# A change to a kernel

A Trainium2 kernel in Tile. Each change is traced through the code before it is run; then its result is given, and at the end why.

## The inputs

From the reference program:

~~~python
kernel_name = 'mk_recurrent_d2_jaxref_r4_2f8faf'
~~~

The reference program's inputs, by name, type and shape:

~~~text
L0_attn_x: float32 [2, 2048, 256]
L0_attn_qkv_w: float32 [256, 768]
L0_attn_qkv_b: float32 [768]
L0_attn_rq_w: float32 [256, 64]
L0_attn_rq_b: float32 [64]
L0_attn_rkv_w: float32 [256, 128]
L0_attn_rkv_b: float32 [128]
L0_attn_rout_w: float32 [64, 256]
L0_attn_rout_b: float32 [256]
L0_attn_out_w: float32 [256, 256]
L0_attn_out_b: float32 [256]
L0_attn_gl_w: float32 [16, 1]
L0_attn_gr_w: float32 [16, 1]
L0_ffn_Wr: float32 [8, 256]
L0_ffn_W1: float32 [8, 256, 1024]
L0_ffn_b1: float32 [8, 1024]
L0_ffn_Wo: float32 [1024, 256]
L0_ffn_bo: float32 [256]
L0_ffn_gamma: float32 [256]
L0_ffn_beta: float32 [256]
L1_attn_ln1_g: float32 [256]
L1_attn_ln1_b: float32 [256]
L1_attn_w_qkv: float32 [256, 768]
L1_attn_b_qkv: float32 [768]
L1_attn_w_out: float32 [256, 256]
L1_attn_b_out: float32 [256]
L1_attn_ln2_g: float32 [256]
L1_attn_ln2_b: float32 [256]
L1_attn_w1: float32 [256, 1024]
L1_attn_b1: float32 [1024]
L1_attn_w2: float32 [1024, 256]
L1_attn_b2: float32 [256]
L1_ffn_wqkv: float32 [2, 256, 1536]
L1_ffn_q_scale: float32 [2, 64]
L1_ffn_k_scale: float32 [2, 64]
L1_ffn_wo: float32 [2, 512, 256]
L1_ffn_ln_g: float32 [2, 256]
L1_ffn_ln_b: float32 [2, 256]
L1_ffn_w1: float32 [2, 256, 1364]
L1_ffn_b1: float32 [2, 1364]
L1_ffn_w2: float32 [2, 682, 256]
L1_ffn_b2: float32 [2, 256]
~~~

## The kernel

This version passes the check below. Parts that the changes do not touch are left out, as marked.

~~~python
from contextlib import ExitStack
import concourse.bass as bass
import concourse.tile as tile
from concourse import mybir
from concourse._compat import with_exitstack
F32 = mybir.dt.float32
AF = mybir.ActivationFunctionType
ALU = mybir.AluOpType
AX = mybir.AxisListType
P = 128
B, S, D = 2, 2048, 256
NT = B * S // P
TPB = S // P
GT = 4
GW = GT * P
NG = NT // GT
GPB = NG // B
E, FF = 8, 1024
I32 = mybir.dt.int32
FT = NT + E - 1
# ... lines 21 to 25 left out
def kernel_body(ctx: ExitStack, tc: tile.TileContext, io: dict, col: dict):
# ... lines 27 to 29 left out
    def sb(pool, shape, tag, bufs=None):
# ... lines 31 to 51 left out
    ati = const.tile([P, NT], I32, name="ati", tag="ati")
# ... lines 53 to 64 left out
    def ln_rsqrt(rs, mv, eps):
        n = mv.shape[1]
        nc.gpsimd.tensor_scalar(rs, mv[:, :, 1], eps, 1.0, ALU.add, ALU.mult)
        nc.gpsimd.tensor_tensor(rs, rs, nhalf[:, 0:n], ALU.pow)
    def normalize(out, in_, mv, rs, i):
        nc.vector.tensor_scalar(out, in_, mv[:, i, 0:1], rs[:, i : i + 1], ALU.subtract, ALU.mult)
    def in_turn(*lanes):
        order = []
        for i, (a, b, lane) in enumerate(lanes):
            total, at = sum(w for w, _ in lane), 0.0
            for w, do in lane:
                order.append((a + (b - a) * (at + w / 2) / total, i, len(order), do))
                at += w
        for _, _, _, do in sorted(order, key=lambda x: x[:3]):
            do()
    def soften(pr, sc, mask, mn):
        nc.vector.tensor_tensor_reduce(pr, sc, mask, 1.0, CAP, ALU.add, ALU.min, mn)
    def weigh16(pool, q, kT, bi, nk, mask, zs, blk, more=None):
        banks = [bank("s") for _ in range(4)]
# ... lines 84 to 139 left out
    def sums():
        return [bank("acc").rearrange("p (b q) -> p b q", q=P) for _ in range(2)]
# ... lines 142 to 146 left out
    def divided(pool, aT, rz):
# ... lines 148 to 152 left out
        for e in range(2):
            h = slice(64 * e, 64 * e + 64)
            nc.vector.tensor_tensor(
# ... lines 156 to 158 left out
                ALU.mult,
            )
        return o
    def project_q(hT, w, q, bq, c):
        mm = bank("s")
# ... lines 164 to 166 left out
        be, bo = bq
        nc.scalar.activation(q[:, :, 0, :], m3, AF.Identity, bias=be[:, c : c + 1], scale=cc("even"))
        nc.vector.tensor_scalar(q[:, :, 1, :], m3, cc("odd"), bo[:, c : c + 1], ALU.mult, ALU.add)
    def project_k(hT, w, kT, bk, c):
        mm = bank("s")
# ... lines 172 to 180 left out
        mm = bank("s")[:, 0 : 2 * P].rearrange("p (b n) -> p b n", b=2)
# ... lines 182 to 194 left out
    def masked_biases(pool, name):
        be = sb(pool, [P, 2], "bqe", 1)
        bo = sb(pool, [P, 2], "bqo", 1)
        b = cols[:, col[name] : col[name] + 2]
        nc.vector.tensor_scalar(be, b, cc("even"), None, ALU.mult)
        nc.vector.tensor_scalar(bo, b, cc("odd"), None, ALU.mult)
# ... lines 201 to 209 left out
        mm = bank("s")[:, 0:D]
# ... lines 211 to 229 left out
    stream = sb(res, [P, NT * D], "stream")
    G = stream.rearrange("p (n d) -> p n d", d=D)
# ... lines 232 to 237 left out
    def rotation_rows(rw, row):
        w = row.rearrange("p (a h d) -> p a h d", a=2, h=2)
        nc.vector.tensor_copy(rw[:, 0:2, :, :], w)
        nc.vector.tensor_scalar(rw[:, 2:4, 0, :], w[:, :, 1, :], -1.0, None, ALU.mult)
# ... lines 242 to 250 left out
    def group(r):
        return slice((r % NG) * GT, (r % NG) * GT + GT)
# ... lines 253 to 258 left out
    def shift(pool, what, r, x, t0=0, nt=GT):
        xs, h = shifted_rows(pool, what, r), x[:, :, P:D]
        b = t0 + nt
        c = min(b, GT - 1)
        nc.sync.dma_start(xs[1:113, t0:b, :], h[0:112, t0:b, :])
        nc.sync.dma_start(xs[113:128, t0:b, :], h[112:127, t0:b, :])
        if t0 < c:
            nc.sync.dma_start(xs[0:1, t0 + 1 : c + 1, :], h[127:128, t0:c, :])
        if b == GT and r % GPB < GPB - 1:
            nc.sync.dma_start(shifted_rows(pool, what, r + 1)[0:1, 0, :], h[127:128, GT - 1, :])
    def gate_head(r):
        x = G[:, group(r), :]
        lane = []
        if r < NG:
# ... lines 273 to 285 left out
            def product(t):
                nc.gpsimd.tensor_tensor(d["sg"][:, t, :], d["sg"][:, t, :], d["yg"][:, t, :], ALU.mult)
# ... lines 288 to 323 left out
    def gate_branch(next_head):
        NR, NM = 2 * NG, 2 * NT
# ... lines 326 to 353 left out
        def weigh64(qT, kT, blk, nk):
            banks = [bank("s") for _ in range(2)]
# ... lines 356 to 394 left out
        x1s, tiles, scores, turns, accs, outs = {}, {}, {}, {}, {}, {}
# ... lines 396 to 414 left out
        def prepare(m):
            l, r, t = m // NT, m // GT, m % GT
            d = tiles[m] = {}
            def begin():
# ... lines 419 to 421 left out
                nc.gpsimd.tensor_tensor(tab, bc(b, 2, [P, 4, 2, 32]), rw[l], ALU.mult)
# ... lines 423 to 452 left out
            def cross(hf):
                if not hf:
                    d["r2"] = sb(pools["scr"], [P, 2, 8, DH], "scr", 5)
                nc.gpsimd.tensor_tensor(
# ... lines 457 to 459 left out
                    ALU.mult,
# ... lines 461 to 468 left out
            def straight():
                nc.vector.tensor_tensor(
# ... lines 471 to 473 left out
                    ALU.mult,
# ... lines 475 to 477 left out
            def scale():
                nc.vector.tensor_tensor(d["sq"], d["sq"], bc(d["inv"], 3, [P, 2, 8, DH]), ALU.mult)
# ... lines 480 to 499 left out
        def sum_block(i):
            n, blk = i // 2, i % 2
            if not blk:
                accs[n] = [
                    bank("acc")[:, 0 : 4 * (DH + 1)].rearrange("p (b u d) -> p b u d", b=2, u=2) for _ in range(2)
# ... lines 505 to 507 left out
        def divide(n):
# ... lines 509 to 514 left out
            for w in range(2):
                nc.vector.tensor_tensor(
                    o[:, :, :, w, :], acc[w][:, :, :, 0:DH], bc(rz[:, w, :, :], 3, [P, 2, 2, DH]), ALU.mult
# ... lines 518 to 534 left out
        def project_tile(n):
# ... lines 536 to 538 left out
            for c in range(4):
                nc.tensor.matmul(
                    mm[:, 0:D],
                    lhsT=oT[:, c // 2, c % 2, :, :].rearrange("p b q -> p (b q)"),
                    rhs=wo[n // NT][:, c, :],
# ... lines 544 to 548 left out
            nc.vector.tensor_tensor(x1s[r][:, t, :], mm[:, 0:D], G[:, n % NT, :], ALU.add)
            if n == NT - 1:
# ... lines 551 to 553 left out
        def finish(n):
            return [(0.5, lambda: divide(n)), (0.5, lambda: turn_out(n)), (1, lambda: project_tile(n))]
        def attention(r):
            lane = []
            for i in range(2 * GT * r, 2 * GT * (r + 1)):
                n, odd = i // 2 - 1, i % 2
                def small(i=i, odd=odd):
                    if i + 1 < 2 * NM:
                        score(i + 1)
                    sum_block(i)
                    if odd and i + 1 < 2 * NM:
                        divide(i // 2)
                lane += [(1, lambda i=i: turn_weights(i)), (1, lambda: None), (1.5, small)]
# ... lines 567 to 571 left out
        def forward(r, t0=0, nt=GT):
            d = {}
            l, g = r // NG, r % NG
            ts, w = range(t0, t0 + nt), nt * P
            def begin():
                d["x1"] = x1s[r]
                shift(pe, "xs_b", r, d["x1"], t0, nt)
                d["mv"] = sb(pe, [P, GT, 2], "f_mv", 2)
                d["rs"] = sb(pe, [P, GT], "f_rs", 2)
                d["h2"] = sb(pe, [P, GT, P], "h2", 1)
# ... lines 582 to 584 left out
            def norm(t):
                xs = shifted["xs_b", r]
                normalize(d["h2"][:, t, :], d["x1"][:, t, 0:P], d["mv"], d["rs"], t)
                normalize(xs[:, t, :], xs[:, t, :], d["mv"], d["rs"], t)
            def turn(c):
                tp = bank("tp")
                for i, t in enumerate(ts):
                    nc.tensor.transpose(
                        tp[:, i * P : (i + 1) * P], shifted["xs_b", r][:, t, :] if c else d["h2"][:, t, :], ident
# ... lines 594 to 597 left out
                else:
                    nc.vector.tensor_scalar(out, tp[:, 0:w], cc(f"d_lg{l}", c), cc(f"d_lb{l}", c), ALU.mult, ALU.add)
            def widen(cs):
# ... lines 601 to 610 left out
                for c in cs:
# ... lines 612 to 618 left out
                    nc.vector.scalar_tensor_tensor(
                        d["u"][0:n, c, 0:w], linear, cc(f"d_b1a{l}", c, n), ge[0:n], ALU.add, ALU.mult
                    )
            def narrow(t):
                x1, i = d["x1"][:, t, :], t - t0
# ... lines 624 to 633 left out
                nc.vector.tensor_tensor(G[:, g * GT + t, :], mm[:, 0:D], x1, ALU.add)
            lane = [(0.1, begin), (3, lambda: None)]
            lane += [(0.7, lambda t=t: moments(t)) for t in ts]
            lane += [(1, lambda: ln_rsqrt(d["rs"][:, t0 : t0 + nt], d["mv"][:, t0 : t0 + nt, :], 1e-5))]
            lane += [(0.5, lambda: None)]
            lane += [(0.7, lambda t=t: norm(t)) for t in ts]
            lane += [(0.7, lambda c=c: turn(c)) for c in range(2)] + [(0.5, lambda: None)]
            lane += [(3.4, lambda c=c: widen(range(c, c + 2))) for c in range(0, HC, 2)]
            if r % NG == NG - 1:
                lane.append((0, (lambda: load_w1(1)) if r < NG else load_c_w1))
            lane += [(2.6, lambda t=t: narrow(t)) for t in ts]
            if l:
                gg = G[:, g * GT + t0 : g * GT + t0 + nt, :]
                lane.append((0.5, lambda: nc.scalar.activation(gg, gg, AF.Silu)))
            if r % NG == NG - 1:
                lane.append((0, (lambda: load_w2(1)) if r < NG else load_c_w2))
# ... lines 650 to 653 left out
        lanes = []
        for r in range(NR):
            lanes.append((r, r + 1, attention(r)))
            ahead = [prepare(m) for m in range(GT * r + 2, min(GT * r + GT + 2, NM))]
            if r == NG - 1:
                ahead.insert(2, [(0, lambda: load_wqkv(1)), (4, lambda: rotation_rows(rw[1], row1)), (4, lambda: None)])
# ... lines 660 to 662 left out
            lanes.append((r, r + (1 if r < NR - 1 else 0.5), sum(ahead, [])))
            if r < NR - 1:
                head = next_head if not r else gate_head(r + 1)
                lanes.append((r - 0.2 if r and r + 1 < NG else r, r + (0.45 if r else 0.35), head))
            if r < NR - 2:
                lanes.append((r + 1.25, r + 2.65, forward(r)) if r < NR - 3 else (r + 1.25, r + 2.35, forward(r)))
        return [prepare(m) for m in range(2)], begin, lanes, forward(NR - 2), [step for _, step in finish(NM - 1)], forward(NR - 1)
    ctx.enter_context(tc.manual_schedule(engines=ordered))
    with ExitStack() as l0_ctx:
        def pool(name, bufs, side, ctx=l0_ctx):
# ... lines 673 to 676 left out
        oh = sb(l0, [P, NT, E], "oh")
# ... lines 678 to 683 left out
        cst_r = sb(ph, [P, GT, D], "sg", 1).rearrange("p t d -> p (t d)")[:, 0 : 2 * (NT * E + E)]
# ... lines 685 to 689 left out
        for g in range(NG):
            xn.append(sb(xp, [P, GT, D], "xn", NG))
# ... lines 692 to 711 left out
        before = cst_a[:, 520:648]
        starts = cst_a[:, 648 : 648 + NT]
        places = cst_a[:, 648 + NT : 648 + NT + 64]
        along, number = (cst_a[:, 648 + NT + 64 + a :][:, 0:n] for a, n in ((0, P), (P, NT)))
# ... lines 716 to 719 left out
        nc.vector.tensor_scalar(brq[:, 0:1], cc("a_brq"), cc("even"), None, ALU.mult)
        nc.vector.tensor_scalar(brq[:, 1:2], cc("a_brq"), cc("odd"), None, ALU.mult)
        logits = [bank("acc") for _ in range(2)]
        def prep(g):
# ... lines 724 to 731 left out
            def scales():
                ln_rsqrt(d["rs"], d["mv"], 1e-5)
                nc.gpsimd.tensor_tensor(d["off"], d["mv"][:, :, 0], d["rs"], ALU.mult)
                nc.gpsimd.tensor_scalar(d["off"], d["off"], -1.0, 0.0, ALU.mult, ALU.add)
# ... lines 736 to 764 left out
        def choose(half):
            ts = slice(half * NT // 2, (half + 1) * NT // 2)
            o, shape = oh[:, ts, :], [P, NT // 2, E]
            lg = logits[half].rearrange("p (t n) -> p t n", n=32)[:, :, 0:E]
            mx = sb(l0, [P, NT // 2], "mx", 2)
            nc.vector.tensor_reduce(mx, lg, AX.X, ALU.max)
            nc.vector.tensor_tensor(o, lg, bc(mx, 2, shape), ALU.is_equal)
            nc.vector.tensor_tensor(o, o, bc(desc, 1, shape), ALU.mult)
# ... lines 773 to 775 left out
        def route():
# ... lines 777 to 791 left out
            def ranks():
                mm = bank("s")
                n = NT * E
# ... lines 795 to 801 left out
                d["rank"] = sb(xr, [P, NT, E], "rank")
# ... lines 803 to 805 left out
            def ends():
                need = sb(xr, [P, E, NT], "need")
                nc.vector.tensor_tensor(need, bc(d["total"], 2, [P, E, NT]), bc(starts, 1, [P, E, NT]), ALU.is_gt)
                ends = [sb(xr, [P, E], f"ends{i}") for i in range(2)]
                nc.vector.tensor_reduce(ends[0], need, AX.X, ALU.add)
                tiles = sb(xr, [P, E], "tiles")
                nc.vector.tensor_copy(tiles, ends[0])
                k, b = 1, 0
                while k < E:
                    nc.vector.tensor_copy(ends[1 - b][:, 0:k], ends[b][:, 0:k])
                    nc.vector.tensor_tensor(ends[1 - b][:, k:E], ends[b][:, k:E], ends[b][:, 0 : E - k], ALU.add)
                    k, b = 2 * k, 1 - b
                d["end"], first = ends[b], ends[1 - b]
                nc.vector.tensor_tensor(first, d["end"], tiles, ALU.subtract)
                nc.vector.tensor_scalar(first, first, float(P), None, ALU.mult)
                d["first"] = first
# ... lines 822 to 829 left out
            def places_of():
                row = d["rank"]
                nc.vector.tensor_tensor(row, row, bc(d["first"], 1, [P, NT, E]), ALU.add)
                nc.vector.tensor_tensor(row, row, oh, ALU.mult)
                at, f, p = (sb(xr, [P, NT], n) for n in ("at", "f", "p"))
                nc.vector.tensor_reduce(at, row, AX.X, ALU.add)
                nc.vector.tensor_scalar(f, at, 1.0 / P, -0.5 + 0.5 / P, ALU.mult, ALU.add)
                nc.vector.tensor_scalar(f, f, 1.5 * 2.0**23, None, ALU.add)
                nc.vector.tensor_scalar(f, f, -1.5 * 2.0**23, None, ALU.add)
                nc.vector.tensor_scalar(p, f, -float(P), None, ALU.mult)
# ... lines 840 to 842 left out
            def tokens_of(g):
                if not g:
                    d["mm"] = bank("s")[:, 0:P]
                    d["pair"] = sb(xr, [P, 64], "pair")
                    nc.gpsimd.tensor_tensor(d["pair"], ident[:, 0:64], ident[:, 64:P], ALU.add)
                ts = slice(g * GT, (g + 1) * GT)
                one = sb(xr, [P, GT, P], "one", 3)
                nc.vector.tensor_tensor(
                    one, bc(d["p"][:, ts], 2, [P, GT, P]), bc(along, 1, [P, GT, P]), ALU.is_equal
                )
                num = sb(xr, [P, GT, 64], "num", 3)
                for t in range(GT):
                    n = g * GT + t
                    nc.vector.tensor_scalar(
                        num[:, t, :], places, d["f"][:, n : n + 1], number[:, n : n + 1], ALU.is_equal, ALU.mult
                    )
                for t in range(GT):
                    h = t % 2
                    nc.tensor.matmul(
# ... lines 862 to 865 left out
                        stop=(g == NG - 1 and t >= GT - 2),
                    )
            def sources():
                both = sb(xr, [P, P], "both")
                nc.vector.tensor_copy(both, d["mm"])
                mm = bank("s")[:, 0:64]
                nc.tensor.matmul(mm, lhsT=both, rhs=d["pair"], start=True, stop=True)
# ... lines 873 to 875 left out
            lane += [(1, f) for f in (counts, ranks, ends, experts_of, places_of)]
            return lane + [(0.7, lambda g=g: tokens_of(g)) for g in range(NG)] + [(0.5, sources)]
# ... lines 878 to 901 left out
        def expert(i):
# ... lines 903 to 915 left out
            def first():
# ... lines 917 to 935 left out
            def second(half):
# ... lines 937 to 948 left out
            def end():
                y = d["y"]
                normalize(y, y, d["mv"], d["rs"], 0)
                nc.gpsimd.tensor_tensor(y, y, late["gamma"], ALU.mult)
                nc.gpsimd.tensor_tensor(y, y, late["beta"], ALU.add)
                nc.sync.dma_start(ysort[i * P : (i + 1) * P, :], y)
            return begin, first, lambda: second(0), lambda: second(1), end
# ... lines 956 to 970 left out
        groups, values, zss, accs, scores, turns, outs, ends = {}, {}, {}, {}, {}, {}, {}, {}
        def head(g):
            d = groups[g] = {}
# ... lines 974 to 976 left out
            def begin():
# ... lines 978 to 983 left out
                if gi:
                    nc.gpsimd.tensor_copy(d["kT"][:, :, 0:P], groups[g - 1]["kT"][:, :, GW:])
                    nc.gpsimd.tensor_copy(d["pooled"], groups[g - 1]["pooled"])
                    nc.gpsimd.tensor_copy(d["rk"], groups[g - 1]["rk"])
# ... lines 988 to 994 left out
            def latent_queries():
# ... lines 996 to 1007 left out
                nc.vector.tensor_scalar(rq[:, :, 1, :], mm, cc("odd"), brq[:, 1:2], ALU.mult, ALU.add)
            def latent_keys():
# ... lines 1010 to 1033 left out
                nc.vector.scalar_tensor_tensor(d["rv"], mm[:, 0:32], 1.0 / 32, brv, ALU.mult, ALU.add)
# ... lines 1035 to 1041 left out
        def score_latent(n, banks):
            g, t = n // GT, n % GT
            rq, rk = groups[g]["rq"], groups[g]["rk"]
# ... lines 1045 to 1069 left out
        def scale_latent(n):
# ... lines 1071 to 1073 left out
            nc.vector.tensor_tensor(pr, pr, bc(zl, 3, [P, 2, 2, 64]), ALU.mult)
        def turn_latent(n):
            pr, _ = scores.pop(("latent", n))
# ... lines 1077 to 1083 left out
        def total_latent(n):
            accs[n] = sums()
            pt, rv = turns.pop(("latent", n)), groups[n // GT]["rv"]
# ... lines 1087 to 1097 left out
        def score(i):
# ... lines 1099 to 1101 left out
            d = groups[n // GT]
# ... lines 1103 to 1114 left out
        def latent_out(n):
            d = outs[n] = {}
            def take():
                d["latT"] = sb(pa, [64, 2, 64], "latT")
                for v in range(2):
# ... lines 1120 to 1122 left out
                    first, second = (cols[h, col[name] : col[name] + 1] for name in ("first", "second"))
                    nc.scalar.activation(lat, acc[:, :, 0, :], AF.Copy, scale=first)
                    nc.vector.scalar_tensor_tensor(lat, acc[:, :, 1, :], second, lat, ALU.mult, ALU.add)
            def spread():
# ... lines 1127 to 1144 left out
                nc.gpsimd.tensor_tensor(d["g2"], rem, bc(gr, 1, [P, 16, 16]), ALU.mult)
            return take, spread
        def finish(n):
            d = outs[n]
            def take():
# ... lines 1150 to 1154 left out
            def divide():
                d["o"] = divided(pa, d["aT"], zss.pop(n))
            lo = lambda: d["o"].rearrange("p b v s d -> p (b v s) d")
            def weigh():
                d["g1"] = sb(pa, [P, 16, 16], "g1")
                nc.gpsimd.tensor_tensor(d["g1"], lo(), bc(gl, 1, [P, 16, 16]), ALU.mult)
# ... lines 1161 to 1166 left out
            def mix():
                nc.vector.tensor_scalar(d["gate"], d["gate"], 1.0, None, ALU.add)
                nc.vector.reciprocal(d["gate"], d["gate"])
                nc.vector.tensor_tensor(lo(), lo(), bc(d["gate"], 2, [P, 16, 16]), ALU.mult)
                nc.gpsimd.tensor_tensor(lo(), lo(), d["rem"], ALU.add)
            def back():
# ... lines 1173 to 1178 left out
            return [take, divide, weigh, gate, mix, back, out]
        def attention(g):
            lane = []
            none = lambda: None
            for n in range(GT * g, GT * (g + 1)):
                divide, weigh, gate, mix, back, out = ends[n - 1] if n else [none] * 6
                take_latent, spread = latent_out(n)
                take, *ends[n] = finish(n)
                ahead = [none] * 3
                if n + 1 < NT:
                    ahead = [lambda f=f, n=n: f(n + 1) for f in (scale_latent, turn_latent, project_values)]
                def small(i, before):
                    turn(i, 1)
                    for f in before:
                        f()
                    if i + 2 < 2 * NT:
                        score(i + 2)
                    total(i)
                first, second = (lambda i=i: turn(i, 0) for i in (2 * n, 2 * n + 1))
                latent = [lambda n=n: total_latent(n), take_latent]
                lane += [(1, first), (1.2, none), (0.8, divide), (0.3, weigh), (0.5, none)]
                lane += [(2.4, lambda n=n, latent=latent: small(2 * n, latent)), (0.3, gate), (1, none), (0.6, spread), (2, none)]
                lane += [(1, second), (0.3, ahead[0]), (0.3, mix), (1.7, none)]
                lane += [(2.4, lambda n=n: small(2 * n + 1, [])), (0.5, take), (0.7, none), (0.6, ahead[2]), (0.7, none)]
                lane += [(0.4, back), (0.7, none), (0.3, ahead[1]), (0.7, none), (0.5, out), (0.5, none)]
            return lane
        in_turn(*((0.25 * g, 0.25 * g + 1.5, prep(g)) for g in range(NG)), (2.3, 2.4, [(1, lambda: choose(0))]))
        ahead = [lambda: project_values(0), lambda: score(0), lambda: score(1)]
        in_turn((0, 1, route()), (0.85, 1.25, head(0)), (1.2, 1.4, [(1, f) for f in ahead]))
# ... lines 1208 to 1211 left out
        weight = sum(w for w, _ in flow) / sum(shares)
# ... lines 1213 to 1215 left out
            pools["tiles"] = tiles_ctx.enter_context(tc.tile_pool(name="tiles", bufs=2, side="right"))
# ... lines 1217 to 1221 left out
        for g in range(NG):
            lanes = [(0, 1, attention(g))]
            if g < NG - 1:
                lanes.append((0.05, 0.75, head(g + 1)))
            share, due = [], due + weight * shares[g]
            while flow and (due > 0 or g == NG - 1):
                due -= flow[0][0]
                share.append(flow.pop(0))
            if g == NG - 1:
                share.append((0.1, experts_done))
            if share:
                lanes.append((0, shares[g] if g == NG - 1 else 1, share))
            if g == NG - 2:
                lanes.append((0.5, 1, [(1, lambda: load_wqkv(0)), (1, load_rotation)]))
            if g == NG - 1:
                first, second = first_tiles
                (_, fetch), *rest = gate_head(0)
                lanes += [(0.02, 0.04, [(1, fetch), (1, lambda: rotation_rows(rw0, row0))])]
                at = shares[g]
                lanes += [(at, 0.62, rest), (0.64, 1, next_head[:AHEAD])]
                lanes += [(0.66, 0.96, first), (0.85, 1.2, second)]
                lanes.append((1, 1.2, [(1, lambda i=i: ends[NT - 1][i]()) for i in range(6)]))
            in_turn(*lanes)
    wd = ctx.enter_context(tc.tile_pool(name="wd", bufs=1, side="left"))
    pe = ctx.enter_context(tc.tile_pool(name="pe", bufs=2, side="left"))
    def main_branch(open_pc):
        pc = None
        bout = b2 = bv = bq = zero_v = None
        def constants():
            nonlocal bout, b2, bv, bq, zero_v
            t = sb(pe, [P, TPB - GT, 4, 32], "base", 1).rearrange("p n a d -> p (n a d)")
            nc.sync.dma_start(t[:, 0:512], io["rows_c"].to_broadcast([P, 512]))
# ... lines 1254 to 1263 left out
        groups, values, zss, accs, scores, turns, outs, ends = {}, {}, {}, {}, {}, {}, {}, {}
# ... lines 1265 to 1268 left out
        def head(g):
            d = groups[g] = {}
# ... lines 1271 to 1277 left out
            def scales():
                v, rs, r2 = d["mv"][:, :, 1], d["rs"], d["r2"]
                ln_rsqrt(rs, d["mv"], 1e-5)
                nc.gpsimd.tensor_tensor(r2, rs, rs, ALU.mult)
                nc.gpsimd.tensor_tensor(r2, r2, v, ALU.mult)
                nc.gpsimd.tensor_scalar(r2, r2, 1e-5, 1.0, ALU.add, ALU.mult)
                nc.gpsimd.tensor_tensor(r2, r2, nhalf[:, 0:GT], ALU.pow)
                nc.gpsimd.tensor_tensor(r2, r2, rs, ALU.mult)
# ... lines 1286 to 1299 left out
            def keys(c):
                if not c:
                    d["kT"] = [room(g, f"kT{v}", P + GW) for v in range(2)]
                    for v, kT in enumerate(d["kT"]):
                        if gi:
                            nc.gpsimd.tensor_copy(kT[:, 64:P], groups[g - 1]["kT"][v][:, GW + 64 :])
# ... lines 1306 to 1319 left out
        def affine(out, tp, c, scale, shift):
            if c:
                nc.scalar.activation(out, tp, AF.Identity, bias=cc(shift, c), scale=cc(scale, c))
            else:
                nc.vector.tensor_scalar(out, tp, cc(scale, c), cc(shift, c), ALU.mult, ALU.add)
        def project_values(n):
            values[n] = project_v(pc, groups[n // GT]["hT"], cw["qkv"], bv, n % GT)
        def score(i):
            n, blk = i // 2, i % 2
            if not blk:
                zss[n] = sb(pc, [P, 2, 2, 4], "zs", 3)
            g, zs = groups[n // GT], zss[n]
            bi = 2 * (n % GT) + blk
            banks = [bank("s")[:, 0 : 2 * P].rearrange("p (v n) -> p v n", v=2) for _ in range(4)]
            for v in range(2):
                for st, sc in enumerate(banks):
                    h = slice(32 * st, 32 * st + 32)
                    nc.tensor.matmul(
                        sc[:, v, :],
                        lhsT=g["q"][v][h, bi, :, :].rearrange("p e q -> p (e q)"),
                        rhs=g["kT"][v][h, 64 + 64 * bi : 192 + 64 * bi],
                        start=True,
                        stop=True,
                    )
            scores[i] = []
            for st, sc in enumerate(banks):
                pr = sb(pc, [P, 2, 2, 64], "pr", 8)
                mn = sb(pc, [P, 2], "mn", 16)
                for v in range(2):
                    soften(
                        pr[:, :, v, :],
                        sc[:, v, :].rearrange("p (k j) -> p k j", j=64),
                        mask_c.rearrange("p (k j) -> p k j", j=64),
                        mn[:, v : v + 1],
                    )
                for v in range(2):
                    w = pr[:, :, v, :]
                    nc.scalar.activation(
                        w, w, AF.Exp, bias=mn[:, v : v + 1], scale=-1.0, accum_out=zs[:, v, blk, st : st + 1]
                    )
                scores[i].append(pr)
        def turn_weights(i):
            turns[i] = []
            for j, prs in enumerate((scores[i][0:2], scores.pop(i)[2:4])):
                tp = bank("tp")
                for a, pr in enumerate(prs):
                    for k in range(2):
                        at = (2 * a + k) * P
                        nc.tensor.transpose(
                            tp[:, at : at + P], pr[:, k, :, :].rearrange("p v j -> p (v j)"), ident
                        )
                pt = sb(pc, [P, 2, 2, P], "pt", 2)
                copy(j, pt.rearrange("p a k q -> p (a k q)"), tp)
                turns[i] += [pt[:, a, :, :] for a in range(2)]
        def total(i):
            n, blk = i // 2, i % 2
            if not blk:
                accs[n] = sums()
            before_v = values[n - 1] if n % TPB else zero_v
            vs = [(before_v, 1), (values[n], 0), (values[n], 1)][blk : blk + 2]
            collect16(turns.pop(i), accs[n], blk, 2, [vt[:, h, :] for vt, h in vs])
        def finish(n):
            d = {}
            g, t = n // GT, n % GT
            def take():
                nc.vector.reciprocal(zss[n], zss[n])
                d["aT"] = sums_out(pc, accs.pop(n))
            def divide():
                d["o"] = divided(pc, d["aT"], zss.pop(n))
            def back():
                d["oT"] = turned_out(pc, d["o"].rearrange("p b v s d -> p b (v s d)"))
            def out():
                if not t:
                    groups[g]["y"] = sb(pe, [P, GT, D], "x1", 3)
                nc.vector.tensor_tensor(
                    groups[g]["y"][:, t, :], times_out(d["oT"], cw["out"]), groups[g]["x"][:, t, :], ALU.add
                )
            return [take, divide, back, out]
        def attention(g):
            lane = []
            none = lambda: None
            for n in range(GT * g, GT * (g + 1)):
                divide, back, out = ends[n - 1] if n else [none] * 3
                take, *ends[n] = finish(n)
                ahead = (lambda n=n: project_values(n + 1)) if n + 1 < NT else none
                def small(i):
                    if i + 2 < 2 * NT:
                        score(i + 2)
                    total(i)
# ... lines 1409 to 1418 stand in the diff
            def moments(t):
                if t == t0:
                    d["mv"] = sb(pc, [P, GT, 2], "f_mv")
                    d["rs"] = sb(pc, [P, GT], "f_rs")
                ln_moments(pc, d["mv"], t, [groups[g]["y"][:, t, :]])
            def norm(t):
                if t == t0:
                    d["h2"] = sb(pc, [P, GT, D], "h2", 1)
                y = groups[g]["y"][:, t, :]
                normalize(d["h2"][:, t, :], y, d["mv"], d["rs"], t)
                nc.gpsimd.tensor_tensor(y, y, b2, ALU.add)
            def turn(c):
                if not c:
                    d["h2T"] = sb(pe, [P, 2, GW], "h2T", 1)
                tp = bank("tp")
                for i, t in enumerate(ts):
                    nc.tensor.transpose(tp[:, i * P : (i + 1) * P], d["h2"][:, t, c * P : (c + 1) * P], ident)
                affine(d["h2T"][:, c, 0:w], tp[:, 0:w], c, "c_ln2_g", "c_ln2_b")
            def again(t):
                if (t - t0) % 2 == 0:
# ... lines 1439 to 1444 stand in the diff
                    d["m"] = [u[:, c, :] for c in range(HC)] + [sb(pe, [P, GW], "ge") for _ in range(8 - HC)]
                for c in cs:
                    mm = bank("s")[:, 0:w]
                    for k in range(2):
                        nc.tensor.matmul(
                            mm,
                            lhsT=cw["w1"][:, k, c * P : (c + 1) * P],
                            rhs=d["h2T"][:, k, 0:w],
                            start=(k == 0),
                            stop=(k == 1),
                        )
                    nc.scalar.activation(d["m"][c][:, 0:w], mm, AF.Gelu, bias=cc("c_b1", c))
            def narrow(t):
                mm = bank("s")[:, 0:D]
                i = t - t0
                for c in range(8):
                    nc.tensor.matmul(
# ... lines 1462 to 1470 stand in the diff
            lane += [(1, lambda: None)]
# ... lines 1472 to 1482 stand in the diff
            if g < NG - 1:
                lanes.append((g + 0.02, g + 0.72, head(g + 1)))
# ... lines 1485 to 1494 stand in the diff
        pools["tasks"] = pd_ctx.enter_context(tc.tile_pool(name="pd", bufs=2, side="left"))
        def open_pc():
            pd_ctx.close()
            tiles_ctx.close()
            return end_ctx.enter_context(tc.tile_pool(name="pc", bufs=2, side="left"))
        head_c, enter, begin_c, next_c, lanes_c, finale = main_branch(open_pc)
        begin_d()
        end, start = 2 * NG, 2 * NG + 0.12
        lanes = list(lanes_d)
        lanes.append((end - 0.52, end, head_c))
        lanes.append((end - 0.75, end, last_but_one[:-6]))
        none = lambda: None
        steps = [divide_d, none, turn_d, none, project_d, enter, begin_c, none, next_c, none]
        lanes.append((end, start, [(1, step) for step in steps]))
        lanes.append((end, start, last_but_one[-6:]))
        lanes.append((start + 0.05, start + 1.25, last_d))
        lanes += [(start + a, start + b, lane) for a, b, lane in lanes_c]
        in_turn(*lanes)
        finale()
def _constants():
    import numpy as np
    i, j = np.arange(P)[:, None], np.arange(P)[None, :]
    r = i % 64
    j3 = np.arange(192)[None, :]
    mask_a = [np.where((j3 >= np.maximum(r, low)) & (j3 < r + 128), 0.0, BIG) for low in (1, 0)]
    mask_c = np.where(j <= r + 64, 0.0, BIG)
    mask_d = np.where((j3 >= r) & (j3 <= r + 128), 0.0, BIG)
    mask_lat = np.where(j - 64 < r // 32, 0.0, BIG)
    desc = np.broadcast_to(E - np.arange(E), (P, E))
    starts = np.broadcast_to(P * np.arange(NT), (P, NT))
    places = np.broadcast_to(np.arange(64), (P, 64))
    number = P * np.arange(NT)[None, :] + i
    cst = np.concatenate([np.eye(P), mask_c, mask_d], 1).astype(np.float32)
    cst_a = np.concatenate([*mask_a, mask_lat, desc, i < j, starts, places, np.broadcast_to(j, (P, P)), number], 1).astype(np.float32)
    te, e8 = np.arange(NT * E), np.arange(E)
    same = te[:, None] % E == np.concatenate([te, e8])[None, :] % E
    upto = np.concatenate([te // E, np.full(E, NT)])[None, :] > te[:, None] // E
    cst_r = (same & upto).astype(np.float32)
    f = np.float32
    half = np.arange(0, DH, 2, dtype=f)
    inv_freq = (f(1.0) / (f(10000.0) ** (half / f(DH)))).astype(f)
    t = np.arange(S, dtype=f)
    freqs = t[:, None] * inv_freq[None, :]
    base = (half + f(0.4 * DH)) / f(1.4 * DH)
    power = (t - f(S // 2)) / f(64.0)
    scale = base[None, :] ** power[:, None]
    cos, sin = np.cos(freqs), np.sin(freqs)
    rot = np.stack([f(-8.0) * cos * scale, cos / scale, f(-8.0) * sin * scale, sin / scale], 1).astype(f)
    return cst, cst_a, cst_r, np.ascontiguousarray(rot)
_DIRECT = [
    "L0_attn_x", "L0_attn_qkv_w", "L0_attn_rq_w", "L0_attn_rkv_w",
    "L0_ffn_Wo", "L1_attn_w_qkv", "L1_attn_w1", "L1_attn_w2",
    "L1_ffn_wqkv",
]
def _layout(a):
    import numpy as np
    d = {n: a[n] for n in _DIRECT}
    d["WrT"] = a["L0_ffn_Wr"].T
    w1 = a["L0_ffn_W1"].reshape(E, 2, P, FF).transpose(0, 2, 1, 3).reshape(E, P, 2 * FF)
    b1 = a["L0_ffn_b1"].reshape(E, FF // P, P).transpose(0, 2, 1)
    d["W1b"] = np.concatenate([w1, b1], 2)
    d["cst"], d["cst_a"], d["cst_r"], d["rot"] = _constants()
    w1 = np.zeros((2, D, 2 * HC - 1, P), np.float32)
    lin, gate = (a["L1_ffn_w1"][..., HID * h : HID * (h + 1)] for h in range(2))
    full = HC - 1
    w1[:, :, 0 : 2 * full : 2] = gate[..., : full * P].reshape(2, D, full, P)
    w1[:, :, 1 : 2 * full : 2] = lin[..., : full * P].reshape(2, D, full, P)
    w1[:, :, 2 * full, : HID - full * P] = lin[..., full * P :]
    w1[:, :, 2 * full, 64 : 64 + HID - full * P] = gate[..., full * P :]
    d["d_w1"] = w1.reshape(2, D, (2 * HC - 1) * P)
    w2 = np.zeros((2, HC * P, D), np.float32)
    w2[:, :HID] = a["L1_ffn_w2"]
    d["d_w2"] = w2
    d["d_wo"] = a["L1_ffn_wo"].reshape(2, 2, 2, 2, DH, D).transpose(0, 3, 2, 1, 4, 5).reshape(2, INNER, D)
    col, parts = {}, []
    def add(name, v):
        v = np.asarray(v, np.float32).reshape(-1)
        n = -(-v.size // P)
        c = np.zeros(n * P, np.float32)
        c[: v.size] = v
# ... lines 1575 to 1581 left out
    add("first", odd == 0)
    add("second", odd == 1)
# ... lines 1584 to 1614 left out
    d["rows_c"] = row(a["L1_attn_b_out"], a["L1_attn_b2"])
# ... lines 1616 to 1634 left out
~~~

## The check

Each version is built for the chip and then run in the instruction-level simulator with its race detector on. The run must end, and the outputs must be finite and agree with the reference within bounds. A version can fail by a data race, a semaphore race, a deadlock, NaN or inf, wrong values, a read of memory that it has not written, or a refusal by the build. The simulator fills memory that was never written with NaN and refuses most reads of bytes that still belong to an earlier tile. Tile gives a tile its slot at its first write; tiles of one tag take their slots in the order in which the code first writes them, while other ready work may be reordered; a deadlock over slots is found when the kernel is built. The race detector takes semaphore waits and drains, with what follows from them, as order. Queue order serves between TensorE's matmuls and transposes, except in the row-tile case below; on another engine it does not order a compute instruction's write after an earlier compute instruction's read, whatever the distance. It also counts as data races, when nothing orders them, two engines on one PSUM bank and 32-partition quadrant, reads included; two matmuls from different row tiles of one tiling mode into one bank and quadrant; and two Pool instructions in which different Q7 cores both read or both write the same 16 partitions, the cores being counted from each operand's start partition. A wait on an engine's compute instruction covers its earlier compute instructions. Most reads of SBUF or PSUM bytes last written under another tensor's name are refused, padding included.

## Change 1, to the kernel above

~~~diff
--- before.py
+++ after.py
@@ -1409,10 +1409,15 @@
                 first, second = (lambda i=i: turn_weights(i) for i in (2 * n, 2 * n + 1))
                 lane += [(1, first), (1.2, none), (0.7, divide), (0.6, none)]
                 lane += [(1.2, lambda n=n: small(2 * n)), (1.8, none), (0.5, back), (1, none)]
+                if n == NT - 1:
+                    lane += [(1, second), (0.5, none), (0.5, out), (0, last_rows[0]), (0.3, last_rows[1]), (0.3, last_rows[2]), (0.7, none)]
+                    lane += [(1.2, lambda n=n: small(2 * n + 1)), (0.3, take), (0.5, none)]
+                    continue
                 lane += [(1, second), (2, none)]
                 lane += [(1.2, lambda n=n: small(2 * n + 1)), (0.3, take), (0.8, none), (0.5, out), (0.8, none), (1, ahead), (0.6, none)]
             return lane
         def forward(g, t0=0, nt=GT):
+            single = nt == 1
             d = {}
             ts = range(t0, t0 + nt)
             w = nt * P
@@ -1439,6 +1444,10 @@
                     d["rr"] = sb(pe, [P, GT, P], "xs_b", 2).rearrange("p (a b) n -> p a (b n)", a=2)
                 d["r", t] = d["rr"][:, (t - t0) % 2, :]
                 nc.sync.dma_start(d["r", t], rows_r[:, g * GT + t, :])
+            def gated(t):
+                out = groups[g]["y"][:, t, :]
+                nc.gpsimd.tensor_tensor(out, out, G[:, g * GT + t, :], ALU.mult)
+                nc.gpsimd.tensor_tensor(out, out, d["r", t], ALU.add)
             def widen(cs):
                 if not cs[0]:
                     u = sb(pe, [P, HC, GW], "u", 1)
@@ -1462,9 +1471,12 @@
                         mm, lhsT=d["m"][c][:, i * P : (i + 1) * P], rhs=cw["w2"][:, c, :], start=(c == 0), stop=(c == 7)
                     )
                 out = groups[g]["y"][:, t, :]
-                nc.vector.tensor_tensor(out, mm, out, ALU.add)
-                nc.gpsimd.tensor_tensor(out, out, G[:, g * GT + t, :], ALU.mult)
-                nc.gpsimd.tensor_tensor(out, out, d["r", t], ALU.add)
+                if single:
+                    nc.vector.tensor_tensor(d["h2"][:, t, :], mm, G[:, g * GT + t, :], ALU.mult)
+                    nc.vector.tensor_tensor(out, d["h2"][:, t, :], out, ALU.add)
+                else:
+                    nc.vector.tensor_tensor(out, mm, out, ALU.add)
+                    gated(t)
                 nc.sync.dma_start(yout[:, g * GT + t, :], out)
             lane = [(0.7, lambda t=t: moments(t)) for t in ts]
             lane += [(0.5, lambda: ln_rsqrt(d["rs"][:, t0 : t0 + nt], d["mv"][:, t0 : t0 + nt, :], 1e-5))]
@@ -1472,11 +1484,17 @@
             lane += [(0.7, lambda t=t: norm(t)) for t in ts] + [(0.3, lambda: None)]
             lane += [(0.7, lambda c=c: turn(c)) for c in range(2)] + [(0.7, lambda: None)]
             lane += [(3.4, lambda c=c: widen((c, c + 1))) for c in range(0, 8, 2)]
-            lane += [(0, lambda t=t: again(t)) for t in ts]
+            if single:
+                lane.insert(0, (0, lambda: again(t0)))
+                lane.append((1, lambda: gated(t0)))
+            else:
+                lane += [(0, lambda t=t: again(t)) for t in ts]
             return lane + [(3.4, lambda t=t: narrow(t)) for t in ts]
         def begin():
             project_values(0)
             score(0)
+        pair, before_last, alone = forward(NG - 1, 0, 2), forward(NG - 1, 2, 1), forward(NG - 1, 3, 1)
+        last_rows = [f for _, f in before_last]
         lanes = []
         for g in range(NG):
             lanes.append((g, g + 1, attention(g)))
@@ -1485,10 +1503,16 @@
             if g < NG - 3:
                 lanes.append((g + 1.27, g + 2.6, forward(g)))
         lanes += [(NG - 1.73, NG - 0.6, forward(NG - 3)), (NG - 0.73, NG - 0.25, forward(NG - 2))]
-        lanes.append((NG - 0.24, NG, forward(NG - 1, 0, 2)))
+        lanes.append((NG - 0.24, NG, pair[:-2]))
         def finale():
-            in_turn((0, 0.6, [(1, step) for step in ends[NT - 1]]), (0, 1, forward(NG - 1, 2, 1)))
-            in_turn((0, 1, forward(NG - 1, 3, 1)))
+            divide, back, out = ends[NT - 1]
+            (_, first), (_, second) = pair[-2:]
+            (_, _, _, _, norm_b, _, turn_b, turn_b2, _, *widen_b, gated_b, narrow_b) = last_rows
+            (rows_c, mom_c, scale_c, _, norm_c, _, turn_c, turn_c2, _, *widen_c, gated_c, narrow_c) = [f for _, f in alone]
+            order = [rows_c, first, norm_b, divide, turn_b, turn_b2, second, back, widen_b[0], out, mom_c, scale_c]
+            order += [*widen_b[1:], gated_b, norm_c, turn_c, turn_c2, narrow_b, *widen_c, gated_c, narrow_c]
+            for step in order:
+                step()
         return [(0.1, constants)] + head(0), enter, begin, lambda: score(1), lanes, finale
     with ExitStack() as end_ctx:
         pd_ctx = ExitStack()
~~~

### Trace

1. The diff, hunk by hunk.
 - attention: for `n == NT - 1` a shorter lane runs `out` of tile NT-2 and `last_rows[0..2]` before the last `small`, then `continue`s.
 - forward: `single = nt == 1`.
 - `gated(t)`: two Pool operations on `y`, with `G` and the `xs_b` row tile.
 - narrow: for `single`, the product goes to `d["h2"][:, t, :]` (tag `h2`, pool `pc`), then is added to `y`; otherwise the old operations.
 - forward's lane: for `single`, `again` moves to the front and `gated` comes after widen.
 - `pair`, `before_last`, `alone`, `last_rows` are made before the lanes.
 - The lane for `pair` loses its two narrows; `finale` issues a hand-written order.

2. Is the arithmetic kept? The old form is (mm + y)·G + r. The new form first runs `gated`: y becomes y·G + r, with `b2` already added in `norm`. Then narrow gives mm·G, plus y. The sum is the same up to rounding. `norm(t0)` precedes `gated` in both single groups, so `b2` is in `y`, and that question closes on `nc.gpsimd.tensor_tensor(y, y, b2, ALU.add)`.

3. Do the unpackings match? For nt = 1 the lane is: rows (0), moments (1), ln_rsqrt (2), none (3), norm (4), none (5), two turns (6, 7), none (8), four widens (9 to 12), gated (13), narrow (14). That is 15 entries. `(_, _, _, _, norm_b, _, turn_b, turn_b2, _, *widen_b, gated_b, narrow_b)` takes norm at 4, turns at 6 and 7, and four widens. The `alone` line agrees: rows, moments and scale are 0, 1 and 2. `pair` has narrow as its last two entries and keeps both `again` calls in `pair[:-2]`.

4. Are the moved moments fed? `before_last` has t0 = 2 and reads `groups[g]["y"][:, 2, :]`. The writer is `out` of tile NT-2, and the new lane places `out` just before `last_rows[1]`. For t = 3, `out` of tile NT-1 stands before `mom_c` in `order`. `divide` and `back` precede that `out`, and `take` ran in the attention lane. All reads have a writer.

5. Do the row tiles jam? Tag `xs_b` has 2 slots. The attention lane of the last group weighs 3·16.2 + 13.3 = 61.9. `last_rows[0]` sits at (48.6 + 10)/61.9, about NG - 0.05. `pair`'s `again` has weight 0 at the end of a lane ending at NG. So the order is b's rows, pair's rows, then `rows_c`. Group NG-2's narrows end at about NG - 0.25, so the first two get slots. `rows_c` waits for `gated_b` (b's slot) or for `second` (pair's slot). Neither needs a later transfer on the sync queue: the stores to `yout` only follow them. No cycle arises here.

6. Tags `f_mv` and `f_rs` in `pc` rotate over the pool's 2 buffers: pair, b, c. Pair's are last read in its norms, well before `mom_c`. `h2T` (1 slot): all `widen_b` steps precede `turn_c`. `u` (1 slot): `second`, the last reader of pair's `u`, precedes `widen_b[0]`, and `narrow_b`, the last reader of b's, precedes `widen_c[0]`. These hold in program order.

7. Tag `h2`: `d["h2"] = sb(pc, [P, GT, D], "h2", 1)`, one slot. Before the change its last readers were the transposes in `turn`. Now `narrow` of a single group also writes and reads it: `nc.vector.tensor_tensor(d["h2"][:, t, :], mm, G[...], ALU.mult)` and then `nc.vector.tensor_tensor(out, d["h2"][:, t, :], out, ALU.add)`. Each group has its own tile, since `d` is per call and `if t == t0` makes a fresh one.

8. Run `finale` for that slot. Pair's `h2` is freed by its turns, before `finale`. `norm_b` writes b's tile and takes the slot. `turn_b` and `turn_b2` read it. Then come `gated_b, norm_c, turn_c, turn_c2, narrow_b`. `norm_c` makes c's tile and its `normalize` on VectorE is that tile's first write. It needs the single slot, which b's tile holds until its last accessor, the VectorE add in `narrow_b`. That add is written after `norm_c`.

9. Can `narrow_b` overtake? Its VectorE operations stand behind `norm_c` on the same engine. Its matmuls stand on TensorE behind the transposes of `turn_c`, which read c's `h2` and so wait for `norm_c`. If either engine keeps its written order, the chain closes: `norm_c` waits for the release of b's `h2`, that waits for `narrow_b`, and that waits behind `norm_c` or `turn_c`. The Trainium skill, on its VectorE and TensorE pages, gives strict FIFO for VectorE and program order for MATMULs, so an instruction stream issued in this order has no way around. The open point is the build's order: `tc.manual_schedule(engines=ordered)` asks for written order on the engines in `ordered`, whose definition is left out. The data of `narrow_b` do not depend on c.

10. Would it instead be a stale read? No: the slot is not handed over while b's tile has accessors left, so c's values cannot overwrite b's product. The symptom is a wait rather than wrong numbers.

11. Remaining: operand legality. `nc.vector.tensor_tensor(d["h2"], mm, G, ALU.mult)` has one PSUM input and one SBUF input on VectorE, which the PSUM page of the Trainium skill allows. `gated` touches SBUF only, so Pool is legal, and its operands are full-partition tiles, so each core stays on its own partitions.

12. Weighing: arithmetic, unpacking, rows and the other tags hold. The one fault is the single `h2` slot, whose holder's new last use is written after the next tile's first write. With written order on VectorE or TensorE it blocks on every run. The forecast is a deadlock over slots at build. The residual chance of a pass rests on the left-out lines, `ordered` among them.

Verdict before the run: it deadlocks (chance of passing: 13 in 100).

### Result

The version deadlocked.

~~~text
DeadlockException: Deadlock detected!
Tile h2_34248 (needed by I-34249, InstTensorScalarPtr from kernel.py::70) is waiting for a slot of tag 'h2' (without tag= or offset=, a tile's tag is its name) of pool 'pc' (bufs=1); all of that tag's slots are held by h2_34164.
If the tiles on a line above must be live at the same time, raise bufs= for their tag or give some of them another tag.
  line 1655, in kernel: with tile.TileContext(nc) as tc:
~~~

## Trying a fix

Steps 8 and 9 found this: h2_34248 is the last tile's `h2`, first written by `normalize` (kernel.py::70, I-34249); h2_34164, held for `narrow_b`, occupies the one slot. The product needs a home outside `h2`; the `G` slice, already consumed by `gated`, keeps the written order of `finale`.

~~~diff
--- before.py
+++ after.py
@@ -1473,6 +1473,7 @@
                 out = groups[g]["y"][:, t, :]
                 if single:
-                    nc.vector.tensor_tensor(d["h2"][:, t, :], mm, G[:, g * GT + t, :], ALU.mult)
-                    nc.vector.tensor_tensor(out, d["h2"][:, t, :], out, ALU.add)
+                    gate = G[:, g * GT + t, :]
+                    nc.vector.tensor_tensor(gate, mm, gate, ALU.mult)
+                    nc.vector.tensor_tensor(out, gate, out, ALU.add)
                 else:
                     nc.vector.tensor_tensor(out, mm, out, ALU.add)
~~~

The last accesses to each `h2` become its transposes, and `turn_b2` precedes `norm_c`, so the slot is free in written order. No tile or space is added. The in-place product has identical input and output elements, and follows the Pool read of `G` in `gated`, a dependency Tile tracks. The risks are a later reader of that `G` slice in left-out code, or another slot fault hidden in `finale`; neither appears in the printed lines. Chance of passing: 88 in 100.

The patched version passed the check.

The pass confirms that moving the product out of `h2` closes the deadlock and leaves the outputs within bounds; it was not run on a chip. The patch cures the fault and keeps the order in `finale`. It gives up the contents of the `G` slice, and the multiply now also waits for the Pool read in `gated`. No other printed place needs the same repair. That no left-out line reads the slice later was an assumption.

## Why change 1 failed

The deciding rule comes from the message and the check's description: a tile takes its slot at its first write, and when all slots of its tag are held, that write waits for a release. When every slot's release depends on work that stands behind that write in its engine's kept order, none comes. Before the change the printed `narrow` did not touch `h2`, so each tile's last printed readers were the transposes in `turn`, ahead of the next tile's first write.

On a chip. The build stops while the instructions are being ordered, so no program exists and nothing reaches a chip.

The trace in hindsight. The forecast was right, by the real cause. Steps 7 and 8 decided it: one slot, and `norm_c` ordered ahead of `narrow_b`.

Step 9 cites the Trainium skill's VectorE and TensorE pages for the strict FIFO of VectorE; the words are on its TensorE and PSUM pages. Hardware FIFO also does not itself decide a wait for a slot at build. The step left open what `ordered` allows; in the result `narrow_b` was not moved ahead.

The counts recompute: 16.2 three times plus 13.3 is 61.9, and the single lane has 15 entries. Step 6's two buffers for `f_mv` and `f_rs` assume the left-out body of `sb`. The patched version keeps the order of `finale`, `rows_c` first included, and passed, so no second fault over slots stood behind the first.

To carry over. When a change gives a tile a later last use, compare that use with the first write of the tile that will need its slot, in the order that the build keeps. With one slot that is the next tile of the tag; with more slots it can be a tile further on.
